# A change to a kernel

A Trainium2 kernel in raw Bass. Each change is traced through the code before it is run; then its result is given, and at the end why.

## The inputs

The reference program's inputs, by name, type and shape:

~~~text
x: float32 [1, 256, 256]
ctx_768: float32 [1, 4096, 192]
mask_1x1xSxS2_bk0: bool [1, 1, 256, 4096]
L0_xattn_ln_gamma: float32 [256]
L0_xattn_ln_beta: float32 [256]
L0_xattn_Wq: float32 [256, 1024]
L0_xattn_Wkv: float32 [192, 2048]
L0_xattn_Wo: float32 [1024, 256]
L0_xattn_bo: float32 [256]
L0_attn_Wqkv_w: float32 [768, 256]
L0_attn_Wqkv_b: float32 [768]
L0_attn_proj: float32 [24, 16]
L0_attn_out_w: float32 [256, 256]
L0_attn_out_b: float32 [256]
L0_ffn_w_q: float32 [2048, 256]
L0_ffn_keys: float32 [8, 64, 2, 128]
L0_ffn_expert_down: float32 [4096, 256]
L0_ffn_expert_up: float32 [4096, 256]
L0_ffn_norm_w: float32 [256]
L1_xattn_Wq: float32 [256, 256]
L1_xattn_bq: float32 [256]
L1_xattn_Wk: float32 [192, 256]
L1_xattn_bk: float32 [256]
L1_xattn_Wv: float32 [192, 256]
L1_xattn_bv: float32 [256]
L1_attn_wq: float32 [256, 256]
L1_attn_bq: float32 [256]
L1_attn_wk: float32 [256, 256]
L1_attn_bk: float32 [256]
L1_attn_wv: float32 [256, 256]
L1_attn_bv: float32 [256]
L1_attn_wo: float32 [256, 256]
L1_attn_bo: float32 [256]
L1_ffn_W_gate_router: float32 [256, 8]
L1_ffn_expert_bias: float32 [8]
L1_ffn_Wg: float32 [8, 256, 192]
L1_ffn_Wu: float32 [8, 256, 192]
L1_ffn_Wd: float32 [8, 192, 256]
L1_ffn_Wg_s: float32 [256, 192]
L1_ffn_Wu_s: float32 [256, 192]
L1_ffn_Wd_s: float32 [192, 256]
~~~

## The kernel

This version passes the check below. Parts that the changes do not touch are left out, as marked.

~~~python
from contextlib import ExitStack
import numpy as np
import concourse.bass as bass
from concourse import mybir
ACT = mybir.ActivationFunctionType
ALU = mybir.AluOpType
AX = mybir.AxisListType
F32 = mybir.dt.float32
BF16 = mybir.dt.bfloat16
U32 = mybir.dt.uint32
I32 = mybir.dt.int32
U8 = mybir.dt.uint8
P = 128
T = 256
TT = T // P
D = 256
DC = D // P
CD = 192
S2 = 4096
BLK = 512
NBLK = S2 // BLK
KT_PER = BLK // P
XH, XD = 16, 64
XP = XH // 2
MASKED = -1e30
LH, LM = 16, 24
EXPERTS = 4096
ET = EXPERTS // P
EH, NK = 8, 64
GS = 16
FF, MOE = 192, 8
FALL = (MOE + 1) * FF
FT = (FALL + P - 1) // P
REM = FF - P
MOE_ORDER = (0, 1, 9, 2, 3, 10, 4, 5, 11, 6, 7, 12, 13, 8)
RING = (3, 4, 5, 6)
ACCS = ((0, 1), (7, 2))
UNITS = 2 * S2 // 1024
COLUMNS = ["L0_xattn_ln_gamma", "L0_xattn_ln_beta", "L0_ffn_norm_w", "L1_xattn_bq", "L1_attn_bq", "L1_attn_bk"]
EPS, RMS_EPS = 1e-5, 1e-6
SCALE_AND_EPS = [(1 + EPS, EPS * EPS), (1.0, EPS), (1 + RMS_EPS, EPS * RMS_EPS), (1.0, EPS), (1.0, EPS), (1.0, EPS)]
ROWS = ["L0_xattn_bo", "L0_attn_v_b", "L0_attn_out_b", "L1_attn_bv", "L1_attn_bo"]
class Chain:
    def __init__(self, eng, sem):
        self.eng, self.sem, self.n = eng, sem, 0
    def __call__(self, ins):
        self.n += 1
        ins.then_inc(self.sem, 1)
        self.eng.wait_ge(self.sem, self.n)
def build(nc, a, out):
    with ExitStack() as ctx:
        def sb(name, shape, dt=F32):
            return ctx.enter_context(nc.sbuf_tensor(name, shape, dt))
        def sem(name):
            return ctx.enter_context(nc.semaphore(name))
        bank = [ctx.enter_context(nc.psum_tensor(f"bank{i}", [P, 512], F32)) for i in range(8)]
        ident = sb("ident", [P, P])
        turns = sb("turns", [P, XH])
        ones = sb("ones", [P, P])
# ... lines 60 to 70 left out
        def column(name, c):
            k = COLUMNS.index(name) * DC + c
            return columns[:, k:k + 1]
        def row(name):
            k = ROWS.index(name) * D
            return rows[:, k:k + D].unsqueeze(1).to_broadcast([P, TT, D])
        region_a = sb("region_a", [P, 14336])
        region_g = sb("region_g", [P, 8192])
# ... lines 79 to 81 left out
        wq = region_a[:, 12288:14336].rearrange("p (c n) -> p c n", c=2)
        o_acc = region_g[:, 0:2048].rearrange("p (m n) -> p m n", m=XP)
        prob = region_g[:, 2048:4096].rearrange("p (b e k) -> p b e k", b=2, e=2)
        mask_w = region_g[:, 6144:8192]
        oT = region_g[:, 2048:4096].rearrange("p (c n) -> p c n", c=8)
        wo = sb("wo", [P, 8, D])
        qT = sb("qT", [P, 8, T])
        qT_flat = qT[:, :, :].rearrange("p m q -> p (m q)")
        region_u = sb("region_u", [P, 8192])
        alpha = region_u[:, 5248:7296].rearrange("p (m t e d) -> p m t e d", m=XP, t=TT, e=2)
        region_d = sb("region_d", [P, 8192])
        probT = region_d[:, 4096:8192].rearrange("p (b e k q) -> p b e k q", b=2, e=2, k=KT_PER)
        wqk2 = region_u[:, 0:2048].rearrange("p (c n) -> p c n", c=DC)
        wv2 = region_u[:, 2048:2560].rearrange("p (c n) -> p c n", c=DC)
        wo2 = region_u[:, 2560:3072].rearrange("p (c n) -> p c n", c=DC)
        proj = region_u[:, 3072:3200]
        minus_half = region_u[:, 3200:3328]
        band = region_u[:, 3328:3840].rearrange("p (t k) -> p t k", t=TT)
        mixT = region_u[:, 3840:4224]
        def part(region, at, size):
            return region[:, at:at + size]
# ... lines 103 to 119 left out
        w_q3 = part(region_d, 0, 4096).rearrange("p (g d) -> p g d", g=2 * EH)
        keysT = part(region_u, 4224, 1024)
        downT = region_d[:, :].rearrange("p (c e) -> p c e", c=DC)
        up = region_u[:, :].rearrange("p (h d) -> p h d", h=ET)
# ... lines 124 to 201 left out
        bias_h = sb("bias_h", [P, TT, BLK], BF16)
        seen = sb("seen", [P, TT, NBLK])
        is_row = sb("is_row", [P, TT])
        any_q = sb("any_q", [P, TT])
        rng = sb("rng", [1, 4 * NBLK])
        rng_i = sb("rng_i", [1, 2], I32)
        blk_ends = sb("blk_ends", [1, 2 * NBLK])
        nm_run = sb("nm_run", [P, XP, TT, 2])
        nm_blk = sb("nm_blk", [P, XP, TT, 2])
        nm_new = sb("nm_new", [P, XP, TT, 2])
        m_diff = sb("m_diff", [P, XP, TT, 2])
        l_blk = sb("l_blk", [P, XP, TT, 2])
        l_run = sb("l_run", [P, XP, TT, 2])
        x_in, ident_in, columns_in, weights_in, mask_in, small_in, wkv_in, wo_in = (
            sem(n) for n in ("x_in", "ident_in", "columns_in", "weights_in", "mask_in", "small_in", "wkv_in", "wo_in"))
# ... lines 217 to 219 left out
        consts_set = sem("consts_set")
        blocks_seen, blocks_counted, range_set = sem("blocks_seen"), sem("blocks_counted"), sem("range_set")
        xn_ready, xnT_psum, xnT_ready = sem("xn_ready"), sem("xnT_psum"), sem("xnT_ready")
        q_psum, q_ready = sem("q_psum"), sem("q_ready")
        bias_ready, kv_psum, k_ready, v_ready = (
            sem(n) for n in ("bias_ready", "kv_psum", "k_ready", "v_ready"))
        s_ready, nm_blk_ready, nm_ready, diff_ready, prob_ready, alpha_ready = (
            sem(n) for n in ("s_ready", "nm_blk_ready", "nm_ready", "diff_ready", "prob_ready", "alpha_ready"))
        pT_psum, pT_even, pT_odd, o_psum, o_scaled, o_added = (
            sem(n) for n in ("pT_psum", "pT_even", "pT_odd", "o_psum", "o_scaled", "o_added"))
        l_scaled, l_added, run_kept = sem("l_scaled"), sem("l_added"), sem("run_kept")
        l_ready, recip_psum = sem("l_ready"), sem("recip_psum")
        oT_ready, y_psum, x_ready = sem("oT_ready"), sem("y_psum"), sem("x_ready")
        var_ready, root_ready = sem("var_ready"), sem("root_ready")
        stored = sem("stored")
        late_w_in, ctxT_in, ctx_rows_in, masks5_in, moe_in, moe_small_in = (
            sem(n) for n in ("late_w_in", "ctxT_in", "ctx_rows_in", "masks5_in", "moe_in", "moe_small_in"))
        q4_psum, q4_ready, qk4_psum, qk4_ready = (
            sem(n) for n in ("q4_psum", "q4_ready", "qk4_psum", "qk4_ready"))
        s4_psum, nm4_ready, diff4_ready, p4_ready, alpha4_ready, p4T_psum, p4T_ready0, p4T_ready1, o4_psum, o4_added = (
            sem(n) for n in ("s4_psum", "nm4_ready", "diff4_ready", "p4_ready", "alpha4_ready", "p4T_psum",
# ... lines 241 to 270 left out
        def refine_rstd(dve, step):
            step(nc.vector.reciprocal(rstd[:, :], root[:, :]))
            step(nc.vector.scalar_tensor_tensor(newton[:, :], var[:, :], -0.5, rstd[:, :], ALU.mult, ALU.mult))
            step(nc.vector.tensor_tensor(newton[:, :], newton[:, :], rstd[:, :], ALU.mult))
            step(nc.vector.scalar_tensor_tensor(rstd[:, :], newton[:, :], 1.5, rstd[:, :], ALU.add, ALU.mult))
        def take_root(act, nth):
            act.wait_ge(var_ready, nth)
            nc.scalar.activation(root[:, :], var[:, :], ACT.Sqrt).then_inc(root_ready, 1)
# ... lines 279 to 293 left out
        def within(b, last):
            return nc.s_assert_within(b, 0, last)
        def kept(t):
            return x_res[:, t]
        def summed(banks):
            return lambda t: bank[banks[t]][:, 0:D]
        def add_residual(banks):
            for t in range(TT):
                nc.tensor.matmul(bank[banks[t]][:, 0:D], lhsT=ident[:, :], rhs=x_res[:, t, :], start=True, stop=False)
        def turn_xn(pe, nth, into, spare=0, spare_bank=7):
            for k in range(spare):
                nc.tensor.transpose(bank[spare_bank][:, k % 4 * P:(k % 4 + 1) * P], ident[:, :], ident[:, :])
            for t in range(TT):
                pe.wait_ge(xn_ready, TT * (nth - 1) + t + 1)
                for c in range(DC):
                    mm = nc.tensor.transpose(into[c][:, t * P:(t + 1) * P],
                                             xn[:, t, c * P:(c + 1) * P], ident[:, :])
                    if t == TT - 1:
                        mm.then_inc(xnT_psum, 1)
# ... lines 313 to 326 left out
        USERS = [("kv", 0), ("kv", 1)]
        for p in range(XP):
            USERS += [(p, 0), (p, 1)] + ([("kv", p + 2)] if p + 2 < XP else [])
        def slot_of(*user):
            return USERS.index(user) % 2
        def keep_first(act, nth, banks):
            act.wait_ge(xn_ready, TT * nth - 1)
            nc.scalar.copy(x_res[:, 0], bank[banks[0]][:, 0:D]).then_inc(x_ready, 1)
        def keep_second(banks):
            nc.vector.tensor_copy(x_res[:, 1], bank[banks[1]][:, 0:D]).then_inc(x_ready, 1)
        block = ctx.enter_context(nc.Block())
        @block.sync
        def _(sp):
            sp.dma_start(x_res[:, :, :], a["x"].rearrange("(t p) d -> p t d", p=P)).then_inc(x_in, 16)
            sp.dma_start(ident[:, :], a["ident"]).then_inc(ident_in, 16)
            sp.dma_start(mask_w.bitcast(U32).rearrange("p (t w) -> p t w", t=TT),
                         a["mask"].rearrange("(t p) w -> p t w", p=P)).then_inc(mask_in, 16)
            sp.dma_start(columns[:, :], a["columns"]).then_inc(columns_in, 16)
            sp.dma_start(wq, a["Wq"].rearrange("(c p) n -> p c n", p=P)).then_inc(weights_in, 16)
            sp.dma_start(blk_ends[:, :], a["block_ends"]).then_inc(small_in, 16)
            sp.dma_start(wkv[:, 0, :], a["Wkv"][0:P]).then_inc(wkv_in, 16)
            for k in range(2):
                own, cols = slice(64 * k, 64 * k + 64), slice(1024 * k, 1024 * k + 1024)
                sp.dma_start(wkv[own, 1, cols], a["Wkv"][P:CD, cols]).then_inc(wkv_in, 16)
            sp.wait_ge(range_set, 1)
            first = sp.value_load(rng_i[0:1, 0:1], min_val=0, max_val=NBLK - 1)
            n_blocks = sp.value_load(rng_i[0:1, 1:2], min_val=1, max_val=NBLK)
            def load_block(b):
                sp.dma_start(ctx_a[:, :], a["ctxT"][0:P, bass.ds(b * BLK, BLK)]).then_inc(ctx_landed, 16)
                for k in range(2):
                    sp.dma_start(ctx_b[64 * k:64 * k + 64, :], a["ctxT"][P:CD, bass.ds(b * BLK, BLK)]
                                 ).then_inc(ctx_landed, 16)
            load_block(within(first, NBLK - 1))
            sp.dma_start(rows[:, :], a["rows"].partition_broadcast(P)).then_inc(rows_in, 16)
            with sp.Fori(0, n_blocks) as i:
                sp.wait_ge(kv_psum, i * XP + XP)
                load_block(within(first + i + 1, NBLK))
            sp.dma_start(wo[:, :, :], a["Wo"].rearrange("(c p) n -> p c n", p=P)).then_inc(wo_in, 16)
            for dst, name in ((wqk2, "wqk2"), (wv2, "wv2"), (wo2, "wo2")):
                sp.dma_start(dst, a[name].rearrange("(c p) n -> p c n", p=P)).then_inc(lin_in, 16)
            for dst, name in ((proj, "proj"), (minus_half, "minus_half"), (mixT, "mixT"), (qk_bias[:, :], "qk_bias")):
                sp.dma_start(dst, a[name]).then_inc(lin_in, 16)
            sp.dma_start(band, a["band"].rearrange("p (t k) -> p t k", t=TT)).then_inc(lin_in, 16)
# ... lines 370 to 401 left out
            for t in range(TT):
                sp.wait_ge(x_ready, 10 + t)
                sp.dma_start(out.rearrange("(t p) d -> p t d", p=P)[:, t], x_res[:, t, :]).then_inc(stored, 16)
            sp.wait_ge(stored, 32)
        @block.tensor
        def _(pe):
            pe.wait_ge(ident_in, 16)
            pe.wait_ge(consts_set, 2)
            turn_xn(pe, 1, (bank[0], bank[1]))
            pe.wait_ge(weights_in, 16)
            pe.wait_ge(xnT_ready, 2)
            for m in range(8):
                dst = bank[4 + m // 2][:, (m % 2) * T:(m % 2 + 1) * T]
                for c in range(DC):
                    mm = nc.tensor.matmul(dst, lhsT=wq[:, c, m * P:(m + 1) * P], rhs=xnT[:, c, :],
                                          start=c == 0, stop=c == DC - 1)
                if m % 2:
                    mm.then_inc(q_psum, 1)
                if m == 1:
                    pe.wait_ge(blocks_seen, 1)
                    for t in range(TT):
                        mm = nc.tensor.matmul(bank[2][0:1, 0:NBLK], lhsT=ones[:, 0:1], rhs=seen[:, t, :],
                                              start=t == 0, stop=t == TT - 1)
                    mm.then_inc(blocks_counted, 1)
            def keys_and_values(p):
                own, s = slice(p * P, (p + 1) * P), slot_of("kv", p)
                half, k = p // KT_PER, p % KT_PER
                cols = slice(1024 + half * 512, 1024 + half * 512 + 512)
                tile = slice(k * P, (k + 1) * P)
                nc.tensor.matmul(bank[2 * s][:, :], lhsT=wkv[:, 0, own], rhs=ctx_a[:, :], start=True, stop=False)
                nc.tensor.matmul(bank[2 * s + 1][:, :], lhsT=ctx_a[:, tile], rhs=wkv[:, 0, cols],
                                 start=True, stop=False)
                nc.tensor.matmul(bank[2 * s][:, :], lhsT=wkv[0:64, 1, own], rhs=ctx_b[0:64, :],
                                 start=False, stop=True)
                mm = nc.tensor.matmul(bank[2 * s + 1][:, :], lhsT=ctx_b[64:128, tile], rhs=wkv[64:128, 1, cols],
                                      start=False, stop=True)
                mm.then_inc(kv_psum, 1)
            pe.wait_ge(wkv_in, 48)
            pe.wait_ge(blocks_counted, 1)
            pe.wait_ge(range_set, 1)
            n_blocks = pe.value_load(rng_i[0:1, 1:2], min_val=1, max_val=NBLK)
            pe.wait_ge(q_ready, 4)
            def turn(p, t, base16, base32):
                u = 2 * p + t
                for e in range(2):
                    pe.wait_ge(prob_ready, base32 + (2 * u + e + 3))
                    pe.wait_ge((pT_even, pT_odd)[e], base16 + (u + 3))
                    for k in range(KT_PER):
                        mm = nc.tensor.transpose(bank[4 + e][:, k * P:(k + 1) * P],
                                                 prob[:, u % 2, e, k * P:(k + 1) * P], ident[:, :])
                    mm.then_inc(pT_psum, 1)
            def values(p, base8, base16):
                m, into = p % XP, bank[6 + p % 2]
                pe.wait_ge(o_added, base8 + (p + 3))
                pe.wait_ge(alpha_ready, base16 + (2 * p + 6))
                for t in range(TT):
                    nc.tensor.transpose(into[:, T + t * P:T + (t + 1) * P],
                                        alpha[:, m, t].rearrange("p e d -> p (e d)"), ident[:, :])
                if p >= 0:
                    pe.wait_ge(v_ready, base8 + (KT_PER if p < KT_PER else XP))
                pe.wait_ge(pT_even, base16 + (2 * p + 5))
                pe.wait_ge(pT_odd, base16 + (2 * p + 5))
                for k in range(KT_PER):
                    for e in range(2):
                        mm = nc.tensor.matmul(into[64 * e:64 * e + 64, 0:T],
                                              lhsT=v_blk[:, k, (2 * m + e) * XD:(2 * m + e + 1) * XD],
                                              rhs=probT[:, m % 2, e, k, :], start=k == 0, stop=k == KT_PER - 1)
                mm.then_inc(o_psum, 1)
            with pe.Fori(0, n_blocks) as i:
# ... lines 471 to 474 left out
                def scores(p, t):
# ... lines 476 to 484 left out
                    for e in range(2):
                        own = slice(64 * e, 64 * e + 64)
                        mm = nc.tensor.matmul(bank[2 * s + e][:, :], lhsT=qT[own, p, t * P:(t + 1) * P],
                                              rhs=keys[own, p, :], start=True, stop=True)
                    mm.then_inc(s_ready, 1)
                pe.wait_ge(ctx_landed, base48 + 48)
# ... lines 491 to 493 left out
                for p in range(XP):
                    scores(p, 0)
                    if p == XP - 1:
                        values(p - 2, base8, base16)
                    if p >= 1:
                        turn(p - 1, 1, base16, base32)
                    if p < XP - 1:
                        values(p - 2, base8, base16)
                    scores(p, 1)
                    turn(p, 0, base16, base32)
                    if p + 2 < XP:
                        keys_and_values(p + 2)
            values(-2, n_blocks * 8, n_blocks * 16)
            turn(-1, 1, n_blocks * 16, n_blocks * 32)
            values(-1, n_blocks * 8, n_blocks * 16)
            pe.wait_ge(l_ready, 1)
            pe.wait_ge(k_ready, n_blocks * XP)
            pe.wait_ge(v_ready, n_blocks * XP)
            for p in range(XP):
                for t in range(TT):
                    for e in range(2):
                        mm = nc.tensor.matmul(bank[p // 2][64 * e:64 * e + 64, p % 2 * T + t * P:p % 2 * T + (t + 1) * P],
                                              lhsT=l_blk[:, p, t, e:e + 1].to_broadcast([P, XD]), rhs=ident[:, :],
                                              start=True, stop=True)
                if p % 2:
                    mm.then_inc(recip_psum, 1)
            pe.wait_ge(wo_in, 16)
            for c in range(8):
                if c % 2 == 0:
                    pe.wait_ge(oT_ready, c // 2 + 1)
                for t in range(TT):
                    mm = nc.tensor.matmul(bank[4 + t][:, 0:D], lhsT=oT[:, c, t * P:(t + 1) * P], rhs=wo[:, c, :],
                                          start=c == 0, stop=c == 7)
            mm.then_inc(y_psum, 1)
            pe.wait_ge(sim_in, 32)
            for c in range(DC):
                for g in range(2 * EH):
                    mm = nc.tensor.matmul(bank[(3, 2, 6, 7)[2 * c + g // EH]][:, (g % EH) * NK:(g % EH + 1) * NK],
                                          lhsT=w_q3[:, g, c * P:(c + 1) * P], rhs=keysT[:, g * NK:(g + 1) * NK],
                                          start=True, stop=True)
                    if g % EH == EH - 1:
                        mm.then_inc(wsim_psum, 1)
# ... lines 536 to 552 left out
            def of_head(x, g, c, cols):
                return x[32 * g:32 * g + 32, c, cols]
            def scores2(c):
                if c >= 1:
                    pe.wait_ge(mix_ready, 4 * c)
                for t in range(TT):
                    for g in range(4):
                        mm = nc.tensor.matmul(bank[4 + g][:, t * T:(t + 1) * T],
                                              lhsT=of_head(q2T, g, c, slice(t * P, (t + 1) * P)),
                                              rhs=of_head(k2T, g, c, slice(0, T)), start=True, stop=True)
                        if t == TT - 1:
                            mm.then_inc(s2_psum, 1)
# ... lines 565 to 578 left out
            def turn2(c, g):
                h = 4 * c + g
                pe.wait_ge(p2_ready, h + 1)
                if h >= 2:
                    pe.wait_ge((p2T_even, p2T_odd)[g % 2], h // 2)
                for j in range(TT):
                    for t in range(TT):
                        mm = nc.tensor.transpose(bank[g % 2][:, (2 * j + t) * P:(2 * j + t + 1) * P],
                                                 p2[:, c % 2, g, t, j * P:(j + 1) * P], ident[:, :])
                mm.then_inc(p2T_psum, 1)
            def head_rows(c, g, cols):
                return bank[2 + c % 2][32 * g:32 * g + 32, cols]
            def values2(c):
                pe.wait_ge(p2T_even, 2 * c + 2)
                pe.wait_ge(p2T_odd, 2 * c + 2)
                if c >= 2:
                    pe.wait_ge(pvhT_ready, c - 1)
                for j in range(TT):
                    for g in range(4):
                        mm = nc.tensor.matmul(head_rows(c, g, slice(0, T)), lhsT=v2[:, j, 4 * c + g, :],
                                              rhs=p2T[c % 2][:, g, j * T:(j + 1) * T], start=j == 0, stop=j == TT - 1)
                mm.then_inc(pv2_psum, 1)
            def products(c):
                pe.wait_ge(s2_ready, 4 * c + 4)
                for j, cols in ((0, slice(0, T)), (1, slice(P, T))):
                    for g in range(4):
                        mm = nc.tensor.matmul(bank[4 + g][:, j * T:j * T + T - j * P],
                                              lhsT=of_head(fkT, g, c, slice(j * P, (j + 1) * P)),
                                              rhs=of_head(fqT, g, c, cols), start=True, stop=True)
                        if j == 1:
                            mm.then_inc(mix_psum, 1)
            def mixed_values(c):
                pe.wait_ge(mix_ready, 4 * (c + 1))
                for g in range(4):
                    nc.tensor.matmul(head_rows(c, g, slice(T, 2 * T)), lhsT=v2[:, 0, 4 * c + g, :],
                                     rhs=mixed[:, c % 2, g, 0:T], start=True, stop=False)
                for g in range(4):
                    mm = nc.tensor.matmul(head_rows(c, g, slice(T + P, 2 * T)), lhsT=v2[:, 1, 4 * c + g, :],
                                          rhs=mixed[:, c % 2, g, T:T + P], start=False, stop=True)
                mm.then_inc(hv_psum, 1)
            def turn_features(f, first):
                for c in range(4):
                    for t in range(TT):
                        mm = nc.tensor.transpose(bank[first + c // 2][:, (c % 2) * T + t * P:(c % 2) * T + (t + 1) * P],
                                                 f[:, t, 4 * c:4 * c + 4, :].rearrange("p h m -> p (h m)"), ident[:, :])
                    if c % 2:
                        mm.then_inc(fT_psum, 1)
            def turn_back(c):
                pe.wait_ge(pvhT_ready, c + 1)
                for w in range(2):
                    for t in range(TT):
                        mm = nc.tensor.transpose(bank[4 + 2 * w + t][:, c * P:(c + 1) * P],
                                                 pvhT[:, c, w, t * P:(t + 1) * P], ident[:, :])
                mm.then_inc(turned_psum, 1)
# ... lines 633 to 736 left out
            def keys4(i, half):
                return slice(i * 1024 + half * 512, i * 1024 + half * 512 + 512)
            def scores4_a(i, t):
                if i >= 1:
                    pe.wait_ge(p4_ready, 2 * (TT * (i - 1) + t + 1))
                for half in range(2):
                    nc.tensor.matmul(bank[2 * t + half][:, :], lhsT=qk_a[:, t * P:(t + 1) * P],
                                     rhs=ctxT_a[:, keys4(i, half)], start=True, stop=False)
            def scores4_b(i, half, t):
                own = slice(64 * t, 64 * t + 64)
                return nc.tensor.matmul(bank[2 * t + half][:, :], lhsT=qk_b[own, :], rhs=ctxT_b[own, keys4(i, half)],
                                        start=False, stop=True)
            def turn4(u):
                for half in range(2):
                    pe.wait_ge(p4_ready, 2 * u + half + 1)
                    if u >= 1:
                        pe.wait_ge((p4T_ready0, p4T_ready1)[half], u)
                    for k in range(4):
                        mm = nc.tensor.transpose(bank[4 + half][:, k * P:(k + 1) * P],
                                                 p4[:, u % 2, half * 512 + k * P:half * 512 + (k + 1) * P], ident[:, :])
                    mm.then_inc(p4T_psum, 1)
            def values4(u):
                i = u // TT
                if u >= 2:
                    pe.wait_ge(o4_added, u - 1)
                for k in range(8):
                    if k % 4 == 0:
                        pe.wait_ge((p4T_ready0, p4T_ready1)[k // 4], u + 1)
                    mm = nc.tensor.matmul(bank[6 + u % 2][:, 0:CD], lhsT=p4T[:, u % 2, k * P:(k + 1) * P],
                                          rhs=ctx_rows[:, i * 8 + k, :], start=k == 0, stop=k == 7)
                mm.then_inc(o4_psum, 1)
# ... lines 768 to 847 left out
            def gate_and_up(n):
                m, b = MOE_ORDER[n], RING[n % 4]
                size = min(P, FALL - m * P)
                if n >= 4:
                    pe.wait_ge(h6_ready, n - 3)
                for w, at in ((wg6, 0), (wu6, T)):
                    for c in range(DC):
                        mm = nc.tensor.matmul(bank[b][0:size, at:at + T], lhsT=w[:, c, m * P:m * P + size],
                                              rhs=xnT[:, c, :], start=c == 0, stop=c == DC - 1)
                mm.then_inc(up6_psum, 1)
# ... lines 858 to 873 left out
            def down_shared():
                pe.wait_ge(h6_ready, FT)
                pe.wait_ge(expert_added, 3)
                for t in range(TT):
                    nc.tensor.matmul(bank[ACCS[0][t]][:, 0:D], lhsT=h6[:, MOE, t * P:(t + 1) * P], rhs=wd6[:, MOE, :],
                                     start=True, stop=False)
                    nc.tensor.matmul(bank[ACCS[0][t]][:, 0:D], lhsT=h6[0:REM, FT - 1, t * P:(t + 1) * P],
                                     rhs=wd6[0:REM, FT - 1, :], start=False, stop=True).then_inc(y_psum, 1)
            for n in range(FT):
                gate_and_up(n)
# ... lines 884 to 887 left out
        def _(act):
# ... lines 889 to 894 left out
            for j in range(4):
                act.wait_ge(q_psum, j + 1)
                nc.scalar.activation(qT[:, 2 * j:2 * j + 2, :], bank[4 + j][:, :].rearrange("p (m q) -> p m q", m=2),
                                     ACT.Copy, scale=XD ** -0.5).then_inc(q_ready, 1)
            act.wait_ge(range_set, 1)
            n_blocks = act.value_load(rng_i[0:1, 1:2], min_val=1, max_val=NBLK)
            def turned_half(p, t, e, base32):
                u = 2 * p + t
                act.wait_ge(pT_psum, base32 + (2 * u + e + 3))
                nc.scalar.copy(probT[:, p % XP % 2, e, :, t * P:(t + 1) * P],
                               bank[4 + e][:, :].rearrange("p (k q) -> p k q", k=KT_PER)
                               ).then_inc((pT_even, pT_odd)[e], 1)
            with act.Fori(0, n_blocks) as i:
# ... lines 908 to 910 left out
                def copy_keys(p):
                    act.wait_ge(kv_psum, base8 + (p + 1))
                    nc.scalar.copy(keys[:, p, :], bank[2 * slot_of("kv", p)][:, :]).then_inc(k_ready, 1)
                def exps(p, t):
                    u, s = 2 * p + t, slot_of(p, t)
                    act.wait_ge(nm_ready, base16 + (u + 1))
                    if u >= 2:
                        act.wait_ge(pT_psum, base32 + 2 * u)
                    for e in range(2):
                        nc.scalar.activation(prob[:, u % 2, e, :], bank[2 * s + e][:, :], ACT.Exp,
                                             scale=-1.0, bias=nm_new[:, p, t, e:e + 1],
                                             accum_out=l_blk[:, p, t, e:e + 1]).then_inc(prob_ready, 1)
                    act.wait_ge(diff_ready, base16 + (u + 1))
                    nc.scalar.activation(alpha[:, p, t], m_diff[:, p, t, :].unsqueeze(2).to_broadcast([P, 2, XD]), ACT.Exp
                                         ).then_inc(alpha_ready, 1)
# ... lines 926 to 956 left out
            def exp_features(arg, ready, f):
                for t in range(TT):
                    act.wait_ge(arg, t + 1)
                    nc.scalar.activation(f[:, t, :, 0:LM], f[:, t, :, 0:LM], ACT.Exp).then_inc(ready, 1)
            def copy_features(nth, first, fT, ready):
                for k in range(2):
                    act.wait_ge(fT_psum, nth + k)
                    nc.scalar.activation(fT[:, 2 * k:2 * k + 2, :],
                                         bank[first + k][:, :].rearrange("p (c n) -> p c n", c=2),
                                         ACT.Identity, bias=qk_bias[:, 8:9]).then_inc(ready, 1)
            def exps2(c, g):
                h = 4 * c + g
                act.wait_ge(s2_ready, h + 1)
                for t in range(TT):
                    own = p2[:, c % 2, g, t, :]
                    ins = nc.scalar.activation(own, own, ACT.Exp, scale=-1.0, bias=nm2[:, t, h:h + 1],
                                               accum_out=sum2[:, t, h:h + 1])
                ins.then_inc(p2_ready, 1)
            def copy_p2T(c, g):
                act.wait_ge(p2T_psum, 4 * c + g + 1)
                if c >= 2 and g == 0:
                    act.wait_ge(pv2_psum, c - 1)
                nc.scalar.copy(p2T[c % 2][:, g, :], bank[0][:, :]).then_inc(p2T_even, 1)
            def copy_values(c):
                act.wait_ge(hv_psum, c + 1)
                nc.scalar.copy(pvhT[:, c], bank[2 + c % 2][:, :].rearrange("p (w n) -> p w n", w=2)
                               ).then_inc(pvhT_ready, 1)
# ... lines 984 to 1032 left out
            def copy_p4T(u):
                act.wait_ge(p4T_psum, 2 * u + 1)
                if u >= 2:
                    act.wait_ge(o4_psum, u - 1)
                nc.scalar.copy(p4T[:, u % 2, 0:512], bank[4][:, :]).then_inc(p4T_ready0, 1)
# ... lines 1038 to 1072 left out
                    act.wait_ge(h6_ready, n - 3)
                nc.scalar.activation(silu6[0:size, n % 4, :], bank[RING[n % 4]][0:size, 0:T], ACT.Silu
                                     ).then_inc(silu_ready, 1)
        @block.vector
        def _(dve):
            step = Chain(dve, dve_step)
            nc.vector.memset(ones[:, :], 1.0).then_inc(consts_set, 1)
            nc.vector.memset(nm_run[:, :, :, :], -2 * MASKED).then_inc(consts_set, 1)
            nc.vector.memset(l_run[:, :, :, :], 0.0)
            nc.vector.memset(l_blk[:, XP - 2:XP], 0.0)
            step(nc.vector.memset(o_acc, 0.0))
            dve.wait_ge(x_in, 16)
            def add_bias(name):
                nc.vector.tensor_tensor(x_res[:, :, :], x_res[:, :, :], row(name), ALU.add).then_inc(bias_added, 1)
            def find_blocks():
                dve.wait_ge(mask_in, 16)
                step(nc.vector.tensor_reduce(seen[:, :, :],
                                             mask_w.bitcast(U32).rearrange("p (t b w) -> p t b w", t=TT, b=NBLK),
                                             AX.X, ALU.max))
                nc.vector.tensor_scalar(seen[:, :, :], seen[:, :, :], 1.0, None, ALU.min).then_inc(blocks_seen, 1)
            def find_range():
                dve.wait_ge(small_in, 16)
                dve.wait_ge(blocks_counted, 1)
                counted, ends, both = rng[:, 0:NBLK], rng[:, NBLK:3 * NBLK], rng[:, 3 * NBLK:3 * NBLK + 2]
                begin, minus_n = rng[:, 3 * NBLK + 2:3 * NBLK + 3], rng[:, 3 * NBLK + 3:3 * NBLK + 4]
                step(nc.vector.tensor_scalar(counted, bank[2][0:1, 0:NBLK], 1.0, None, ALU.min))
                step(nc.vector.tensor_tensor(ends.rearrange("p (k b) -> p k b", k=2),
                                             counted.unsqueeze(1).to_broadcast([1, 2, NBLK]),
                                             blk_ends[:, :].rearrange("p (k b) -> p k b", k=2), ALU.mult))
                step(nc.vector.tensor_reduce(both, ends.rearrange("p (k b) -> p k b", k=2), AX.X, ALU.min))
                step(nc.vector.tensor_scalar(begin, both[:, 0:1], float(NBLK), float(NBLK - 1), ALU.add, ALU.min))
                step(nc.vector.tensor_tensor(minus_n, begin, both[:, 1:2], ALU.add))
                step(nc.vector.tensor_scalar(rng[:, 3 * NBLK + 4:3 * NBLK + 5], minus_n, -1.0, 1.0, ALU.mult, ALU.max))
                nc.vector.tensor_copy(rng_i[:, 0:1], begin)
                nc.vector.tensor_copy(rng_i[:, 1:2], rng[:, 3 * NBLK + 4:3 * NBLK + 5]).then_inc(range_set, 1)
            layer_norm(dve, step, kept, xn, after=xn_ready)
            find_blocks()
            find_range()
            step(nc.vector.tensor_reduce(any_q[:, :], seen[:, :, :], AX.X, ALU.max))
            step(nc.vector.reciprocal(is_row[:, :], any_q[:, :]))
            step(nc.vector.tensor_tensor(is_row[:, :], is_row[:, :], any_q[:, :], ALU.mult))
# ... lines 1114 to 1116 left out
            mask_b = mask_w.bitcast(U8).rearrange("p (t k) -> p t k", t=TT)
            nc.vector.tensor_copy(any_q[:, :], any_q[:, :]).then_inc(o_added, 2)
            def add_sums(p, base8, base16):
                m, nth = p % XP, base8 + (p + 3)
                dve.wait_ge(alpha_ready, base16 + (2 * p + 6))
                nc.vector.tensor_tensor(l_run[:, m], l_run[:, m], alpha[:, m, :, :, 0], ALU.mult).then_inc(l_scaled, 1)
                dve.wait_ge(l_scaled, nth)
                nc.vector.tensor_tensor(l_run[:, m], l_run[:, m], l_blk[:, m], ALU.add).then_inc(l_added, 1)
            def add_values(p, base8):
                m, nth, turned = p % XP, base8 + (p + 3), bank[6 + p % 2]
                dve.wait_ge(o_psum, nth)
                nc.vector.tensor_tensor(o_acc[:, m, :], o_acc[:, m, :], turned[:, T:2 * T], ALU.mult
                                        ).then_inc(o_scaled, 1)
                dve.wait_ge(o_scaled, nth)
                nc.vector.tensor_tensor(o_acc[:, m, :], o_acc[:, m, :], turned[:, 0:T], ALU.add).then_inc(o_added, 1)
            with dve.Fori(0, n_blocks) as i:
                base8 = dve.snap(i * 8)
# ... lines 1134 to 1154 left out
                def turned_half(p):
                    dve.wait_ge(pT_psum, base32 + (4 * p + 4))
                    nc.vector.tensor_copy(probT[:, p % 2, 1, :, 0:P],
                                          bank[5][:, :].rearrange("p (k q) -> p k q", k=KT_PER)).then_inc(pT_odd, 1)
                def copy_values(p):
                    dve.wait_ge(kv_psum, base8 + (p + 1))
                    nc.vector.tensor_copy(v_blk[:, p % KT_PER, p // KT_PER * 512:p // KT_PER * 512 + 512],
                                          bank[2 * slot_of("kv", p) + 1][:, :]).then_inc(v_ready, 1)
# ... lines 1163 to 1172 left out
                dve.wait_ge(diff_ready, base16 + 2 * XP)
                nc.vector.tensor_copy(nm_run[:, :, :, :], nm_new[:, :, :, :]).then_inc(run_kept, 1)
                dve.wait_ge(run_kept, i + 1)
            add_sums(-2, n_blocks * 8, n_blocks * 16)
            add_values(-2, n_blocks * 8)
            add_sums(-1, n_blocks * 8, n_blocks * 16)
            dve.wait_ge(l_added, n_blocks * XP + 2)
            step(nc.vector.reciprocal(l_run[:, :, :, :], l_run[:, :, :, :]))
            for t in range(TT):
                ins = nc.vector.tensor_scalar(l_blk[:, :, t, :], l_run[:, :, t, :], is_row[:, t:t + 1], None, ALU.mult)
            ins.then_inc(l_ready, 1)
            add_values(-1, n_blocks * 8)
            dve.wait_ge(o_added, n_blocks * XP + 4)
            for j in range(4):
                dve.wait_ge(recip_psum, j + 1)
                nc.vector.tensor_tensor(oT[:, 2 * j:2 * j + 2, :], o_acc[:, 2 * j:2 * j + 2, :],
                                        bank[j][:, :].rearrange("p (m q) -> p m q", m=2), ALU.mult
                                        ).then_inc(oT_ready, 1)
            dve.wait_ge(rows_in, 16)
            add_bias("L0_xattn_bo")
            dve.wait_ge(y_psum, 1)
            dve.wait_ge(bias_added, 1)
            for t in range(TT):
                ins = nc.vector.tensor_tensor(x_res[:, t], x_res[:, t], bank[4 + t][:, 0:D], ALU.add)
            ins.then_inc(x_ready, 1)
            dve.wait_ge(x_ready, 1)
            layer_norm(dve, step, kept, xn, after=xn_ready)
# ... lines 1200 to 1202 left out
            dve.wait_ge(lin_in, 128)
            step(nc.vector.tensor_scalar(qk_bias[:, 0:8], qk_bias[:, 0:8], 0.5, None, ALU.mult))
            dve.wait_ge(xnT_psum, 4)
            nc.vector.tensor_copy(xnT[:, 1, :], bank[1][:, 0:T]).then_inc(xnT_ready, 1)
# ... lines 1207 to 1217 left out
            def features(b):
                return bank[b][:, :].rearrange("p (h m) -> p h m", h=LH)[:, :, 0:LM]
            def maxima2(c, g):
                h = 4 * c + g
                dve.wait_ge(s2_psum, h + 1)
                if c >= 2:
                    dve.wait_ge(p2T_psum, h - 7)
                for t in range(TT):
                    ins = nc.vector.tensor_tensor_reduce(p2[:, c % 2, g, t, :], bank[4 + g][:, t * T:(t + 1) * T],
                                                         band[:, t, :], -1.0, 3e38, ALU.add, ALU.min,
                                                         accum_out=nm2[:, t, h:h + 1])
                ins.then_inc(s2_ready, 1)
            def copy_p2T(c, g):
                dve.wait_ge(p2T_psum, 4 * c + g + 1)
                if c >= 2 and g == 1:
                    dve.wait_ge(pv2_psum, c - 1)
                nc.vector.tensor_copy(p2T[c % 2][:, g, :], bank[1][:, :]).then_inc(p2T_odd, 1)
            def mix(c):
                if c >= 2:
                    dve.wait_ge(hv_psum, c - 1)
                for g in range(4):
                    dve.wait_ge(mix_psum, 4 * c + g + 1)
                    nc.vector.tensor_tensor(mixed[:, c % 2, g, :], bank[4 + g][:, 0:T + P], mixT, ALU.mult
                                            ).then_inc(mix_ready, 1)
# ... lines 1242 to 1277 left out
            def per_head(k, t):
                return stat[:, k, t].unsqueeze(2).to_broadcast([P, LH, 16])
            def by_head(b):
                return bank[b][:, :].rearrange("p (h d) -> p h d", h=LH)
# ... lines 1282 to 1361 left out
            def one_hots(g, n, at):
                def over(k, size):
                    return chosen_h[:, k, bass.ds(at, GS)].unsqueeze(1).to_broadcast([P, size, GS])
                nc.vector.tensor_tensor(hit_hi[:, g], iota_h[:, 0:ET], over(1, ET), ALU.is_equal).then_inc(hit_ready, 1)
                nc.vector.tensor_tensor(hot_lo[:, g], iota_h, over(0, P), ALU.is_equal)
                dve.wait_ge(hit_ready, n)
                for w in range(3):
                    ins = nc.vector.tensor_tensor(hot_hi[:, g, w], hit_hi[:, g], over(2 + w, ET), ALU.mult)
                ins.then_inc(hot_ready, 1)
            def weigh(g, n, at):
                dve.wait_ge(mixw_psum, n + n)
                for t in range(TT):
                    own = hidden[:, :, bass.ds(at + t * P, GS)]
                    ins = nc.vector.tensor_tensor(own, bank[2 + 2 * g + t][:, :].rearrange("p (h s) -> p h s", h=ET),
                                                  own, ALU.mult)
                ins.then_inc(hidden_ready, 1)
# ... lines 1378 to 1421 left out
            def copy_p4T(u):
                dve.wait_ge(p4T_psum, 2 * u + 2)
                if u >= 2:
                    dve.wait_ge(o4_psum, u - 1)
                nc.vector.tensor_copy(p4T[:, u % 2, 512:1024], bank[5][:, :]).then_inc(p4T_ready1, 1)
            def add_values4(u):
                t = u % TT
                dve.wait_ge(o4_psum, u + 1)
                dve.wait_ge(alpha4_ready, u + 1)
                nc.vector.scalar_tensor_tensor(o4[:, t, :], o4[:, t, :], alpha4[:, u:u + 1], bank[6 + u % 2][:, 0:CD],
                                               ALU.mult, ALU.add).then_inc(o4_added, 1)
            def add_sums4(u):
                t = u % TT
                dve.wait_ge(alpha4_ready, u + 1)
                step(nc.vector.scalar_tensor_tensor(l4[:, t:t + 1], l4[:, t:t + 1], alpha4[:, u:u + 1],
                                                    sum4[:, u, 0:1], ALU.mult, ALU.add))
                step(nc.vector.tensor_tensor(l4[:, t:t + 1], l4[:, t:t + 1], sum4[:, u, 1:2], ALU.add))
# ... lines 1439 to 1453 left out
            for t in range(TT):
                nc.vector.tensor_scalar(o4[:, t, :], o4[:, t, :], l4[:, t:t + 1], None, ALU.mult).then_inc(o4_normed, 1)
            dve.wait_ge(o4T_psum, 2)
            nc.vector.tensor_copy(o4T_b[0:CD - P], bank[1][0:CD - P, 0:T]).then_inc(o4T_ready, 1)
# ... lines 1458 to 1517 left out
            def gated(n):
                m = MOE_ORDER[n]
                size = min(P, FALL - m * P)
                dve.wait_ge(silu_ready, n + 1)
                nc.vector.tensor_tensor(h6[0:size, m, :], bank[RING[n % 4]][0:size, T:2 * T], silu6[0:size, n % 4, :],
                                        ALU.mult).then_inc(h6_ready, 1)
# ... lines 1524 to 1545 left out
        def _(pool):
            nc.gpsimd.memset(prob[:, 1], 0.0).then_inc(prob_ready, 2)
            nc.gpsimd.memset(alpha[:, XP - 2:XP], 0.0).then_inc(alpha_ready, 4)
            nc.gpsimd.memset(probT, 0.0).then_inc(pT_even, 2)
            nc.gpsimd.memset(v_blk[:, :, 1024 - 4 * XD:1024], 0.0).then_inc(pT_odd, 2)
            pool.wait_ge(k_maxed, 1)
            nc.gpsimd.partition_all_reduce(k_stab[:, :], k_max[:, :], P, bass.bass_isa.ReduceOp.max
                                           ).then_inc(k_stab_ready, 1)
def by_tile(m):
    return m.astype(np.float32).reshape(TT, P, T).transpose(1, 0, 2).reshape(P, -1)
def heads_then_rests(w):
    return np.concatenate([w[:, :P].reshape(-1, D), w[:, P:].reshape(-1, D)])
def laid_out(i):
# ... lines 1559 to 1569 left out
    window = (key <= query) & (key >= query - 128)
    mixT = ((key <= query) - 0.25 * window).T.astype(np.float32)
    a = {
        "x": f["x"].reshape(T, D),
        "ctxT": np.ascontiguousarray(np.pad(f["ctx_768"][0].T, ((0, 0), (0, BLK)))),
        "mask": np.ascontiguousarray(f["mask_1x1xSxS2_bk0"].reshape(T, S2)).view(np.uint32),
        "columns": np.concatenate([f[n].reshape(-1, P).T for n in COLUMNS], axis=1),
        "rows": np.concatenate([f[n] for n in ROWS]),
        "Wq": f["L0_xattn_Wq"], "Wkv": f["L0_xattn_Wkv"], "Wo": f["L0_xattn_Wo"],
        "wqk2": wqk.reshape(D, -1), "wv2": np.ascontiguousarray(f["L0_attn_Wqkv_w"][2 * D:].T),
        "wo2": np.ascontiguousarray(f["L0_attn_out_w"].T), "qk_bias": np.concatenate([bqk.reshape(8, P), np.where(np.arange(P) % 32 < LM, 1e-4, 0)[None]]).T.astype(np.float32),
        "proj": proj.reshape(P, P),
        "w_q": f["L0_ffn_w_q"], "keysT": np.ascontiguousarray(f["L0_ffn_keys"].transpose(3, 0, 2, 1).reshape(P, -1)),
        "downT": np.ascontiguousarray(f["L0_ffn_expert_down"].T), "up": f["L0_ffn_expert_up"],
        "ctx": f["ctx_768"][0], "wq4": f["L1_xattn_Wq"],
        "wk4T": np.concatenate([f["L1_xattn_Wk"].T, f["L1_xattn_bk"][:, None]], axis=1),
        "wv4": np.concatenate([f["L1_xattn_Wv"], f["L1_xattn_bv"][None]], axis=0),
        "wq5": f["L1_attn_wq"], "wk5": f["L1_attn_wk"], "wv5": f["L1_attn_wv"], "wo5": f["L1_attn_wo"],
        "wr6": f["L1_ffn_W_gate_router"], "ebias6": f["L1_ffn_expert_bias"],
        "wg6": np.ascontiguousarray(heads_then_rests(np.concatenate([f["L1_ffn_Wg"], f["L1_ffn_Wg_s"][None]]).transpose(0, 2, 1)).T),
        "wu6": np.ascontiguousarray(heads_then_rests(np.concatenate([f["L1_ffn_Wu"], f["L1_ffn_Wu_s"][None]]).transpose(0, 2, 1)).T),
        "wd6": heads_then_rests(np.concatenate([f["L1_ffn_Wd"], f["L1_ffn_Wd_s"][None]])),
        "keep5": by_tile(key > query + 1), "fill5": by_tile(np.where(key > query + 1, 0, -1e9)),
        "iota": np.tile(np.arange(P, dtype=np.float32), (P, 1)),
        "minus_half": minus_half.reshape(P, P),
        "band": by_tile(np.where(window, 0, -10000.0)),
        "mixT": np.concatenate([mixT[:P], mixT[P:, P:]], axis=1),
        "ident": np.eye(P, dtype=np.float32),
        "block_ends": np.stack([np.arange(NBLK) - NBLK, -1 - np.arange(NBLK)]).astype(np.float32).reshape(1, -1),
    }
    return a
def kernel(**inputs):
    import concourse.bacc as bacc
    from concourse.bass_utils import run_bass_kernel_spmd
    nc = bacc.Bacc("TRN2", target_bir_lowering=False, num_devices=1)
    arrays, aps = {}, {}
    for name, v in laid_out(inputs).items():
        arrays[f"in_{name}"] = v
        aps[name] = nc.dram_tensor(f"in_{name}", v.shape, mybir.dt.from_np(v.dtype), kind="ExternalInput").ap()
    out = nc.dram_tensor("out_0_dram", (T, D), F32, kind="ExternalOutput").ap()
    build(nc, aps, out)
    r = run_bass_kernel_spmd(nc, [arrays], core_ids=[0])
    return r.results[0]["out_0_dram"].reshape(1, T, D)
~~~

## The check

Each version is built for the chip and then run in the instruction-level simulator with its race detector on. The run must end, and the outputs must be finite and agree with the reference within bounds. A version can fail by a data race, a semaphore race, a deadlock, NaN or inf, wrong values, a read of memory that it has not written, or a refusal by the build. The simulator fills memory that was never written with NaN and refuses most reads of bytes that still belong to an earlier tile. The race detector takes semaphore waits and drains, with what follows from them, as order. Queue order serves between TensorE's matmuls and transposes, except in the row-tile case below; on another engine it does not order a compute instruction's write after an earlier compute instruction's read, whatever the distance. It also counts as data races, when nothing orders them, two engines on one PSUM bank and 32-partition quadrant, reads included; two matmuls from different row tiles of one tiling mode into one bank and quadrant; and two Pool instructions in which different Q7 cores both read or both write the same 16 partitions, the cores being counted from each operand's start partition. A wait on an engine's compute instruction covers its earlier compute instructions. Most reads of SBUF or PSUM bytes last written under another tensor's name are refused, padding included.

## Change 1, to the kernel above

~~~diff
--- before.py
+++ after.py
@@ -89,6 +89,9 @@
         qT_flat = qT[:, :, :].rearrange("p m q -> p (m q)")
         region_u = sb("region_u", [P, 8192])
         alpha = region_u[:, 5248:7296].rearrange("p (m t e d) -> p m t e d", m=XP, t=TT, e=2)
+        l_T = region_u[:, 7296:7552]
+        l_rep = region_u[:, 7552:7808].rearrange("p (t g k) -> p t g k", t=TT, g=4)
+        pick_pair = region_u[:, 7808:8064].rearrange("p (j n) -> p j n", j=2)
         region_d = sb("region_d", [P, 8192])
         probT = region_d[:, 4096:8192].rearrange("p (b e k q) -> p b e k q", b=2, e=2, k=KT_PER)
         wqk2 = region_u[:, 0:2048].rearrange("p (c n) -> p c n", c=DC)
@@ -228,7 +231,8 @@
         pT_psum, pT_even, pT_odd, o_psum, o_scaled, o_added = (
             sem(n) for n in ("pT_psum", "pT_even", "pT_odd", "o_psum", "o_scaled", "o_added"))
         l_scaled, l_added, run_kept = sem("l_scaled"), sem("l_added"), sem("run_kept")
-        l_ready, recip_psum = sem("l_ready"), sem("recip_psum")
+        l_ready, lT_psum, lT_ready, recip_psum, pick_in = (
+            sem(n) for n in ("l_ready", "lT_psum", "lT_ready", "recip_psum", "pick_in"))
         oT_ready, y_psum, x_ready = sem("oT_ready"), sem("y_psum"), sem("x_ready")
         var_ready, root_ready = sem("var_ready"), sem("root_ready")
         stored = sem("stored")
@@ -350,13 +354,14 @@
                 sp.dma_start(wkv[own, 1, cols], a["Wkv"][P:CD, cols]).then_inc(wkv_in, 16)
             sp.wait_ge(range_set, 1)
             first = sp.value_load(rng_i[0:1, 0:1], min_val=0, max_val=NBLK - 1)
-            n_blocks = sp.value_load(rng_i[0:1, 1:2], min_val=1, max_val=NBLK)
             def load_block(b):
                 sp.dma_start(ctx_a[:, :], a["ctxT"][0:P, bass.ds(b * BLK, BLK)]).then_inc(ctx_landed, 16)
                 for k in range(2):
                     sp.dma_start(ctx_b[64 * k:64 * k + 64, :], a["ctxT"][P:CD, bass.ds(b * BLK, BLK)]
                                  ).then_inc(ctx_landed, 16)
             load_block(within(first, NBLK - 1))
+            n_blocks = sp.value_load(rng_i[0:1, 1:2], min_val=1, max_val=NBLK)
+            sp.dma_start(pick_pair, a["pick_pair"].rearrange("p (j n) -> p j n", j=2)).then_inc(pick_in, 16)
             sp.dma_start(rows[:, :], a["rows"].partition_broadcast(P)).then_inc(rows_in, 16)
             with sp.Fori(0, n_blocks) as i:
                 sp.wait_ge(kv_psum, i * XP + XP)
@@ -408,6 +413,13 @@
             pe.wait_ge(ident_in, 16)
             pe.wait_ge(consts_set, 2)
             turn_xn(pe, 1, (bank[0], bank[1]))
+            for k in range(14):
+                nc.tensor.transpose(bank[3][:, k % 4 * P:(k % 4 + 1) * P], ident[:, :], ident[:, :])
+            pe.wait_ge(blocks_seen, 1)
+            for t in range(TT):
+                mm = nc.tensor.matmul(bank[2][0:1, 0:NBLK], lhsT=ones[:, 0:1], rhs=seen[:, t, :],
+                                      start=t == 0, stop=t == TT - 1)
+            mm.then_inc(blocks_counted, 1)
             pe.wait_ge(weights_in, 16)
             pe.wait_ge(xnT_ready, 2)
             for m in range(8):
@@ -417,12 +429,6 @@
                                           start=c == 0, stop=c == DC - 1)
                 if m % 2:
                     mm.then_inc(q_psum, 1)
-                if m == 1:
-                    pe.wait_ge(blocks_seen, 1)
-                    for t in range(TT):
-                        mm = nc.tensor.matmul(bank[2][0:1, 0:NBLK], lhsT=ones[:, 0:1], rhs=seen[:, t, :],
-                                              start=t == 0, stop=t == TT - 1)
-                    mm.then_inc(blocks_counted, 1)
             def keys_and_values(p):
                 own, s = slice(p * P, (p + 1) * P), slot_of("kv", p)
                 half, k = p // KT_PER, p % KT_PER
@@ -505,22 +511,25 @@
                         keys_and_values(p + 2)
             values(-2, n_blocks * 8, n_blocks * 16)
             turn(-1, 1, n_blocks * 16, n_blocks * 32)
-            values(-1, n_blocks * 8, n_blocks * 16)
             pe.wait_ge(l_ready, 1)
+            for t in range(TT):
+                mm = nc.tensor.transpose(bank[0][:, t * P:(t + 1) * P], l_rep[:, t].rearrange("p g k -> p (g k)"),
+                                         ident[:, :])
+            mm.then_inc(lT_psum, 1)
             pe.wait_ge(k_ready, n_blocks * XP)
             pe.wait_ge(v_ready, n_blocks * XP)
-            for p in range(XP):
-                for t in range(TT):
-                    for e in range(2):
-                        mm = nc.tensor.matmul(bank[p // 2][64 * e:64 * e + 64, p % 2 * T + t * P:p % 2 * T + (t + 1) * P],
-                                              lhsT=l_blk[:, p, t, e:e + 1].to_broadcast([P, XD]), rhs=ident[:, :],
-                                              start=True, stop=True)
-                if p % 2:
-                    mm.then_inc(recip_psum, 1)
+            pe.wait_ge(pick_in, 16)
+            pe.wait_ge(lT_ready, 1)
+            for j in range(2):
+                for g in range(4):
+                    own = slice(32 * g, 32 * g + 32)
+                    mm = nc.tensor.matmul(bank[g][:, j * T:(j + 1) * T], lhsT=pick_pair[own, j, :], rhs=l_T[own, :],
+                                          start=True, stop=True)
+                mm.then_inc(recip_psum, 1)
+            values(-1, n_blocks * 8, n_blocks * 16)
             pe.wait_ge(wo_in, 16)
             for c in range(8):
-                if c % 2 == 0:
-                    pe.wait_ge(oT_ready, c // 2 + 1)
+                pe.wait_ge(oT_ready, c + 1)
                 for t in range(TT):
                     mm = nc.tensor.matmul(bank[4 + t][:, 0:D], lhsT=oT[:, c, t * P:(t + 1) * P], rhs=wo[:, c, :],
                                           start=c == 0, stop=c == 7)
@@ -1079,6 +1088,7 @@
             nc.vector.memset(ones[:, :], 1.0).then_inc(consts_set, 1)
             nc.vector.memset(nm_run[:, :, :, :], -2 * MASKED).then_inc(consts_set, 1)
             nc.vector.memset(l_run[:, :, :, :], 0.0)
+            nc.vector.memset(l_rep, 0.0)
             nc.vector.memset(l_blk[:, XP - 2:XP], 0.0)
             step(nc.vector.memset(o_acc, 0.0))
             dve.wait_ge(x_in, 16)
@@ -1179,15 +1189,22 @@
             dve.wait_ge(l_added, n_blocks * XP + 2)
             step(nc.vector.reciprocal(l_run[:, :, :, :], l_run[:, :, :, :]))
             for t in range(TT):
-                ins = nc.vector.tensor_scalar(l_blk[:, :, t, :], l_run[:, :, t, :], is_row[:, t:t + 1], None, ALU.mult)
+                ins = nc.vector.tensor_scalar(l_rep[:, t, :, 0:2 * XP].rearrange("p g (m e) -> p g m e", m=XP),
+                                              l_run[:, :, t, :].unsqueeze(1).to_broadcast([P, 4, XP, 2]),
+                                              is_row[:, t:t + 1], None, ALU.mult)
             ins.then_inc(l_ready, 1)
+            dve.wait_ge(lT_psum, 1)
+            nc.vector.tensor_copy(l_T, bank[0][:, 0:T]).then_inc(lT_ready, 1)
+            def scale_output(p):
+                dve.wait_ge(recip_psum, p // 4 + 1)
+                nc.vector.tensor_tensor(oT[:, p, :], o_acc[:, p, :], bank[p % 4][:, p // 4 * T:(p // 4 + 1) * T], ALU.mult
+                                        ).then_inc(oT_ready, 1)
+            dve.wait_ge(o_added, n_blocks * XP + 3)
+            for p in range(XP - 1):
+                scale_output(p)
             add_values(-1, n_blocks * 8)
             dve.wait_ge(o_added, n_blocks * XP + 4)
-            for j in range(4):
-                dve.wait_ge(recip_psum, j + 1)
-                nc.vector.tensor_tensor(oT[:, 2 * j:2 * j + 2, :], o_acc[:, 2 * j:2 * j + 2, :],
-                                        bank[j][:, :].rearrange("p (m q) -> p m q", m=2), ALU.mult
-                                        ).then_inc(oT_ready, 1)
+            scale_output(XP - 1)
             dve.wait_ge(rows_in, 16)
             add_bias("L0_xattn_bo")
             dve.wait_ge(y_psum, 1)
@@ -1595,6 +1612,8 @@
         "band": by_tile(np.where(window, 0, -10000.0)),
         "mixT": np.concatenate([mixT[:P], mixT[P:, P:]], axis=1),
         "ident": np.eye(P, dtype=np.float32),
+        "pick_pair": np.stack([np.arange(P)[:, None] % 32 == 2 * (np.arange(P)[:, None] // 32 + 4 * j) + np.arange(P)[None] // XD
+                               for j in range(2)], axis=1).astype(np.float32).reshape(P, -1),
         "block_ends": np.stack([np.arange(NBLK) - NBLK, -1 - np.arange(NBLK)]).astype(np.float32).reshape(1, -1),
     }
     return a
~~~

### Trace

1. The diff, hunk by hunk.
 - Views on region_u: `l_T` 7296:7552, `l_rep` 7552:7808 as [P,2,4,32], `pick_pair` 7808:8064 as [P,2,128].
 - Semaphores `lT_psum`, `lT_ready` and `pick_in` are added beside `l_ready` and `recip_psum`.
 - Sync queue: the load of `n_blocks` moves behind `load_block`, and a DMA fills `pick_pair`.
 - TensorE start: 14 spare transposes go into bank 3, and the block-count matmuls (bank 2) move ahead of the q projection.
 - TensorE tail: transposes of `l_rep` into bank 0, eight K=32 matmuls into banks 0 to 3, `recip_psum` now reaches 2, `values(-1)` moves behind them, and the wait on `oT_ready` becomes c+1.
 - VectorE: memset of `l_rep`, a `tensor_scalar` into `l_rep`, a copy bank 0 to `l_T`, and `scale_output(p)` per pair with `add_values(-1)` between p=6 and p=7.
 - Host: the `pick_pair` array.

2. Space and aliasing. `alpha` ends at 5248+2048 = 7296, where `l_T` begins, and `pick_pair` ends at 8064, below 8192. No tensor is added, so SBUF does not grow. Of the printed views only `up` covers these columns. Its load and some views of region_u are among the lines left out, so no finding rests on them.

3. Early block count. Could PE's wait on `blocks_seen` close a cycle? VectorE runs `layer_norm`, then `find_blocks()`, which waits only for `mask_in` and its own steps. It needs nothing from PE after `turn_xn`. `find_range` then waits `blocks_counted`, which PE gives before `weights_in`. No cycle. `ones` is covered by `pe.wait_ge(consts_set, 2)`, and `seen` by `blocks_seen`. Bank 3 receives full-height transposes of `ident`, loaded under `ident_in`, and no printed engine reads bank 3 then.

4. Sync queue. `rng_i[0:1, 1:2]` is written before `range_set` 1 and never again in the printed lines. The later `value_load` reads the same value. `load_block(first)` does not need `n_blocks`. The array [128,256] matches the [P,2,128] destination, and PE has `pe.wait_ge(pick_in, 16)`.

5. `l_rep` writes. The memset carries no increment, but `step(nc.vector.memset(o_acc, 0.0))` behind it is waited for and covers it. The `tensor_scalar` output is [P,4,8,2] with steps 32, 2, 1. Its input is [P,8,2] broadcast over 4. Three free dimensions, fp32, in SBUF, with an fp32 [P,1] scalar. Columns 16 to 31 of each group stay at 0, so the transpose reads no unwritten bytes.

6. Values. Transposed, row 32g+2m+e of bank 0, column t*128+q, holds the factor of (m,t,e). `pick_pair[32g+k, j, n]` is 1 where k = 2(g+4j) + n//64. Bank g, half j, therefore receives pair m = g+4j with e = n//64. `scale_output(p)` reads `bank[p % 4][:, p // 4 * T:(p // 4 + 1) * T]`: p=0 gives bank 0 half 0, p=5 gives bank 1 half 1, p=7 gives bank 3 half 1. The arithmetic matches.

7. Bank 0 before the new transposes. Do old readers remain, since `k_ready` and `v_ready` are waited for only afterwards? `turn(-1, 1, ...)` has u=-1 and waits `prob_ready` n*32+2 at e=1, which is the whole count (2 from the memset, 32 per trip). So every `exps` read is finished. `l_ready` covers VectorE's earlier `copy_values`. For `copy_keys`, scores consume `keys` before the last exps, though part of `scores` is left out. Bank 0 is then read by `tensor_copy(l_T, bank[0][:, 0:T])` after `lT_psum` 1, and PE waits `lT_ready` 1 before writing it again. That exchange is ordered.

8. Row tiles of the K=32 matmuls. Group g starts at partition 32g and writes only bank g, at j=0 and j=1 alike. No two different row tiles of this mode share a bank. lhsT [32,128] and rhs [32,256] start in the same quadrant, and the output is 256 fp32 columns inside one bank.

9. Counts of the tail. `o_added` starts at 2 and gains 8 per trip and 1 from `add_values(-2)`, making n*8+3, the value VectorE awaits. `values(-1)` waits `o_added` n*8+2 and `pT_even`/`pT_odd` n*16+3. ACT and VectorE give the last halves after `turn(-1,1)` without needing `recip_psum` in the printed lines. VectorE reaches `add_values(-1)` after seven scalings, which need only `recip_psum` 1 and 2, both issued by PE ahead of `values(-1)`. No cycle. `oT_ready` rises to 8 and PE waits 1 to 8.

10. `oT` shares 2048:4096 with `prob`. The last reads of `prob` are the transposes of `turn(-1,1)`, ahead of the matmul carrying `recip_psum`. VectorE's wait covers them. `o_acc[:, 6]` is final at n*8+3, and `o_acc[:, 7]` is read only after n*8+4.

11. Does the half-bank split hold banks 0 to 3 apart between PE and VectorE? PE runs j=0: g=0..3 into banks 0..3 columns 0:256, then `mm.then_inc(recip_psum, 1)`, value 1. With no wait between, it runs j=1: g=0..3 into banks 0..3 columns 256:512, value 2. VectorE at p=0 executes `dve.wait_ge(recip_psum, p // 4 + 1)`, that is 1, and reads `bank[0][:, 0:256]`. The j=1, g=0 matmul writes bank 0, all four quadrants, with no wait on that read. Nor does the read wait for value 2. p=1, 2 and 3 repeat this on banks 1, 2 and 3.

12. Could another wait order the pair? Between `lT_ready` and the end of the j loops PE has no wait at all. VectorE's own wait `o_added` n*8+3 concerns its earlier addition, given before `l_ready`, and says nothing of j=1. The columns are disjoint, but the Trainium skill's PSUM page states that a TensorE write and a VectorE read collide by bank and quadrant, disjoint columns included. The removed code had each bank complete under its own count: `bank[j]` was read after `recip_psum` j+1, when both halves were written. The new order gives up that property.

13. Remaining place: y matmuls use banks 4 and 5 after `values(-1)`, whose `pT_even`/`pT_odd` waits cover the turned-half readers. `values(-1)` writes bank 7, away from the scalings.

14. Weighing. The layout, counts and early matmuls close. The unordered pair of step 11, j=1 matmul against `scale_output(0..3)`, exists on every run, because no semaphore separates the two. It comes before any later use of the results. The forecast is a data race by PSUM bank conflict on banks 0 to 3.

Verdict before the run: it fails with a data race (chance of passing: 4 in 100).

### Result

The version failed with a data race.

~~~text
PsumBankConflict: PSUM bank conflict (core 0): DVE READ(bank0) and the earlier PE WRITE(bank0) both use PSUM bank 0, partitions 0-31, and nothing orders them: the earlier instruction is PE instruction #605 and engine DVE is only synchronized with PE instructions through #604.
Prior Instruction I-826 :  PE Matmult out=[dt.float32@bank0_set+256:[[512, 128], [1, 256]]] in=[dt.float32@region_u_set+7296:[[8192, 32], [1, 256]], dt.float32@region_u_set+7936:[[8192, 32], [1, 128]]] start_tensor_calc=True stop_tensor_calc=True tile_size=(32, 128) tile_position=(0, 0) 
Current Instruction I-3220 : DVE TensorTensor wait:S[recip_psum]>=1 out=[dt.float32@region_g_set+2048:[[8192, 128], [1, 256]]] in=[dt.float32@region_g_set:[[8192, 128], [1, 256]], dt.float32@bank0_set:[[512, 128], [1, 256]]] op=AluOpType.mult  update:S[oT_ready]++1
~~~

## Trying a fix

Step 11 found this: PE #605 (I-826) writes `bank0` at +256 with `pick_pair` at 7936, the j=1 half, while DVE I-3220 waits only for `recip_psum` 1, hence #604. A repair can finish each bank before its count; swapping loops does so and keeps early scaling.

~~~diff
--- before.py
+++ after.py
@@ -521,7 +521,7 @@
             pe.wait_ge(pick_in, 16)
             pe.wait_ge(lT_ready, 1)
-            for j in range(2):
-                for g in range(4):
-                    own = slice(32 * g, 32 * g + 32)
+            for g in range(4):
+                own = slice(32 * g, 32 * g + 32)
+                for j in range(2):
                     mm = nc.tensor.matmul(bank[g][:, j * T:(j + 1) * T], lhsT=pick_pair[own, j, :], rhs=l_T[own, :],
                                           start=True, stop=True)
@@ -1197,5 +1197,5 @@
             nc.vector.tensor_copy(l_T, bank[0][:, 0:T]).then_inc(lT_ready, 1)
             def scale_output(p):
-                dve.wait_ge(recip_psum, p // 4 + 1)
+                dve.wait_ge(recip_psum, p % 4 + 1)
                 nc.vector.tensor_tensor(oT[:, p, :], o_acc[:, p, :], bank[p % 4][:, p // 4 * T:(p // 4 + 1) * T], ALU.mult
                                         ).then_inc(oT_ready, 1)
~~~

Bank g receives both halves before `recip_psum` g+1, and pair p waits for p % 4 + 1, so no later matmul of this group touches a bank being read. The count now ends at 4, all given before `values(-1)`, so no cycle arises. Each bank keeps one row tile. The remaining risk is a fault hidden behind this one, likely in an omitted load over `l_T` or `pick_pair`; the printed lines show none. Chance of passing: 89 in 100.

The patched version passed the check.

The run confirms that the race on banks 0 to 3 is gone and that nothing hidden behind it shows; the patched version was not run on a chip. The patch cures the fault: `recip_psum` g+1 now means both halves of bank g are written. Pairs 2 and 3 now wait for six and eight of these matmuls instead of four, and pair 0 for two. The forecast's remark on an omitted load is a guess at left-out lines. The 14 spare transposes were not tested alone.

## Why change 1 failed

The deciding rule comes from the Trainium skill's PSUM page: a PE write and a VectorE read of one bank and 32-partition quadrant must be ordered, even at disjoint columns. Before the change each `bank[j]` was read under count j+1, after both of its halves. A chip would be at risk too: the page reports error 1004 and wrong read data when such accesses overlap. This kernel on a chip is not run.

The trace in hindsight. Steps 11 and 12 decided it, and both hold, the account of the removed per-bank counts included. One detail of step 9 is false, without effect on the verdict: VectorE gives no half after `turn(-1,1)`. Its `turned_half` exists only inside the loop and last waits for a count that `turn(7, 0)` reaches, so the halves of `turn(-1,1)` are ACT's. Step 3 leaned on `layer_norm`, whose definition is left out, step 7 on `scores`, partly left out, and step 2 left the unseen views of region_u open. The pass of the patched version bears out, for the simulator, the layout of step 6, the aliasing of steps 2 and 10, the early block count of step 3 and the tail counts of step 9, except that `recip_psum` now reaches 4.

To carry over. When a matmul loop signals part-way, check for each semaphore value whether PE later writes, with nothing ordering that write after the access, a PSUM bank and quadrant that the released VectorE or ScalarE access uses, even at other columns.
